# A change to a kernel

A Trainium2 kernel in Tile for eight cores. Each change is traced through the code before it is run; then its result is given, and at the end why.

## The inputs

From the reference program:

~~~python
kernel_name = 'mk_flamingo_gated_d1_seqx_r8_89dc6f'
~~~

The reference program's inputs, by name, type and shape, before any split over the cores:

~~~text
x: bfloat16 [8, 100, 256]
ctx_2048: bfloat16 [8, 1444, 256]
g_xattn: bfloat16 [1]
g_ffn: bfloat16 [1]
L0_xattn_Wq: bfloat16 [256, 2048]
L0_xattn_Wk: bfloat16 [256, 2048]
L0_xattn_Wv: bfloat16 [256, 2048]
L0_xattn_Wo: bfloat16 [2048, 256]
L0_ffn_gate_w: bfloat16 [64, 256]
L0_ffn_w_gate: bfloat16 [64, 176, 256]
L0_ffn_w_up: bfloat16 [64, 176, 256]
L0_ffn_w_down: bfloat16 [64, 256, 176]
L0_ffn_sh_gate: bfloat16 [352, 256]
L0_ffn_sh_up: bfloat16 [352, 256]
L0_ffn_sh_down: bfloat16 [256, 352]
~~~

## The kernel

This version passes the check below.

~~~python
import concourse.bass as bass
import concourse.tile as tile
from concourse import mybir
from concourse.masks import make_identity
F32 = mybir.dt.float32
BF16 = mybir.dt.bfloat16
ACT = mybir.ActivationFunctionType
ALU = mybir.AluOpType
AX = mybir.AxisListType
CORES = ("core_a", "core_b", "hbm")
S, D, NK, H, HD = 100, 256, 1444, 16, 128
E, F, EL, FS = 64, 176, 8, 352
CAP = 150
KT = 12
KLAST = NK - 11 * 128
GH = 4
GN = GH * S
FT = EL * F // 128
LO, HI = 1e-18, 1e18
SPLIT = ((0, 64), (64, 36))
def input_shard_spec():
    return {
        "x": (CORES, None, None),
        "ctx_2048": (CORES, None, None),
        "L0_ffn_w_gate": (CORES, None, None),
        "L0_ffn_w_up": (CORES, None, None),
        "L0_ffn_w_down": (CORES, None, None),
    }
def kernel(tc, ins, outs):
    nc = tc.nc
    out = outs[0]
    with (
        tc.sbuf_pool(name="big", bufs=1) as big,
        tc.sbuf_pool(name="work", bufs=2) as work,
        tc.psum_pool(name="ps_s", bufs=4) as ps_s,
        tc.psum_pool(name="ps_o", bufs=1) as ps_o,
        tc.psum_pool(name="ps_m", bufs=2) as ps_m,
    ):
        x_sb = big.tile([S, D], BF16, name="x_sb")
        ctx = big.tile([128, KT, D], BF16, name="ctx")
        ctx_d = ins["ctx_2048"][0]
        wq = [big.tile([128, 2, 512], BF16, name=f"wq{g}") for g in range(4)]
        wk = [big.tile([128, 2, 512], BF16, name=f"wk{g}") for g in range(4)]
        wv = big.tile([128, 2, H * HD], BF16, name="wv")
        wo = big.tile([128, H, D], BF16, name="wo")
        wq_d = ins["L0_xattn_Wq"][:, :].rearrange("(k p) n -> p k n", p=128)
        wk_d = ins["L0_xattn_Wk"][:, :].rearrange("(k p) n -> p k n", p=128)
        wv_d = ins["L0_xattn_Wv"][:, :].rearrange("(k p) n -> p k n", p=128)
        wo_d = ins["L0_xattn_Wo"][:, :].rearrange("(h p) n -> p h n", p=128)
        def cols(g):
            return slice(g * 512, (g + 1) * 512)
        def ctx_load(eng, a, b):
            eng.dma_start(ctx[:, a:b, :], ctx_d[a * 128 : b * 128, :].rearrange("(k p) d -> p k d", p=128))
        ones = big.tile([128, 512], BF16, name="ones")
        nc.vector.memset(ones[:], 1.0)
        nc.vector.memset(ctx[32:64, 11, :], 0.0)
        nc.vector.memset(ctx[64:128, 11, :], 0.0)
        nc.sync.dma_start(x_sb[:], ins["x"][0])
        nc.scalar.dma_start(wk[0][:], wk_d[:, :, cols(0)])
        nc.sync.dma_start(wq[0][:], wq_d[:, :, cols(0)])
        ctx_load(nc.scalar, 0, 4)
        ctx_load(nc.sync, 4, 8)
        ctx_load(nc.sync, 8, 11)
        nc.sync.dma_start(ctx[0:KLAST, 11, :], ctx_d[11 * 128 : NK, :])
        for g in range(1, 4):
            nc.sync.dma_start(wk[g][:], wk_d[:, :, cols(g)])
            nc.sync.dma_start(wq[g][:], wq_d[:, :, cols(g)])
            if g == 1:
                gsc = big.tile([128, 2], BF16, name="gsc")
                nc.sync.dma_start(gsc[:, 0:1], ins["g_xattn"][:].unsqueeze(0).to_broadcast([128, 1]))
                nc.sync.dma_start(gsc[:, 1:2], ins["g_ffn"][:].unsqueeze(0).to_broadcast([128, 1]))
                nc.sync.dma_start(wv[:, :, 0:1024], wv_d[:, :, 0:1024])
                nc.sync.dma_start(wo[:, 0:8, :], wo_d[:, 0:8, :])
        nc.sync.dma_start(wv[:, :, 1024:2048], wv_d[:, :, 1024:2048])
        nc.sync.dma_start(wo[:, 8:16, :], wo_d[:, 8:16, :])
        gw = big.tile([E, D], BF16, name="gw")
        nc.sync.dma_start(gw[:], ins["L0_ffn_gate_w"][:, :])
        wg = big.tile([128, FT, D], BF16, name="wg")
        wu = big.tile([128, FT, D], BF16, name="wu")
        wd = big.tile([128, 2, EL * F], BF16, name="wd")
        nc.sync.dma_start(
            wg[:], ins["L0_ffn_w_gate"][:, :, :].rearrange("e f d -> (e f) d").rearrange("(p t) d -> p t d", t=FT)
        )
        nc.sync.dma_start(
            wu[:], ins["L0_ffn_w_up"][:, :, :].rearrange("e f d -> (e f) d").rearrange("(p t) d -> p t d", t=FT)
        )
        for m in range(2):
            nc.sync.dma_start(
                wd[:, m, :].rearrange("p (e f) -> p e f", e=EL),
                ins["L0_ffn_w_down"][:, m * 128 : (m + 1) * 128, :].rearrange("e p f -> p e f"),
            )
        shg = big.tile([128, 3, D], BF16, name="shg")
        shu = big.tile([128, 3, D], BF16, name="shu")
        shd = big.tile([128, 2, FS], BF16, name="shd")
        for t, nm in ((shg, "L0_ffn_sh_gate"), (shu, "L0_ffn_sh_up")):
            nc.sync.dma_start(t[:, 0:2, :], ins[nm][0:256, :].rearrange("(k p) d -> p k d", p=128))
            nc.sync.dma_start(t[0:96, 2, :], ins[nm][256:352, :])
        nc.sync.dma_start(shd[:], ins["L0_ffn_sh_down"][:, :].rearrange("(k p) f -> p k f", p=128))
        mhalf = big.tile([S, 1], F32, name="mhalf")
        nc.gpsimd.memset(mhalf[:], -0.5)
        idf = big.tile([128, 128], F32, name="idf")
        make_identity(nc, idf[:])
        idb = big.tile([128, 128], BF16, name="idb")
        nc.vector.tensor_copy(idb[:], idf[:])
        onef = big.tile([128, 1], F32, name="onef")
        nc.vector.memset(onef[:], 1.0)
        pre = big.tile([1, 1], F32, name="pre")
        nc.scalar.activation(pre[:], onef[0:1, :], ACT.Exp)
        ctxT = big.tile([128, 2, KT * 128], BF16, name="ctxT")
        qkT = big.tile([128, 2, H * S], BF16, name="qkT")
        wgT = big.tile([128, 2, EL * F], BF16, name="wgT")
        wuT = big.tile([128, 2, EL * F], BF16, name="wuT")
        wdT = big.tile([128, FT, D], BF16, name="wdT")
        shgT = big.tile([128, 2, FS], BF16, name="shgT")
        shuT = big.tile([128, 2, FS], BF16, name="shuT")
        shdT = big.tile([128, 3, D], BF16, name="shdT")
        gwT = big.tile([128, 2, E], F32, name="gwT")
        xT_all = [big.tile([128, 8, 2 * n], BF16, name=f"xT_all{i}") for i, (_, n) in enumerate(SPLIT)]
        w_all = big.tile([EL, 8, 2 * S], BF16, name="w_all")
        y_all = [big.tile([128, 8, 2 * n], BF16, name=f"y_all{i}") for i, (_, n) in enumerate(SPLIT)]
        fin_all = big.tile([S, 8, D], BF16, name="fin_all")
        xT_own = [big.tile([128, 2 * n], BF16, name=f"xT_own{i}") for i, (_, n) in enumerate(SPLIT)]
        wT_own = big.tile([E, 2 * S], BF16, name="wT_own")
        y_own = [big.tile([128, 8, 2 * n], BF16, name=f"y_own{i}") for i, (_, n) in enumerate(SPLIT)]
        fin_own = big.tile([S, D], BF16, name="fin_own")
        x1 = big.tile([S, D], F32, name="x1")
        lall = big.tile([S, H], F32, name="lall")
        rall = big.tile([S, H], F32, name="rall")
        wba = [big.tile([128, 8 * n], BF16, name=f"wba{i}") for i, (_, n) in enumerate(SPLIT)]
        wkT = [big.tile([128, GH, D], BF16, name=f"wkT{i}") for i in range(2)]
        pbuf = [big.tile([128, KT, GN], BF16, name=f"pbuf{i}") for i in range(2)]
        def layernorm(src, dst, meanwhile=None):
            st = work.tile([S, 6], F32, name="bnst")
            mv = work.tile([S, 2], F32, name="bnmv")
            rs = work.tile([S, 1], F32, name="bnrs")
            nc.vector.bn_stats(st[:], src)
            nc.vector.bn_aggr(mv[:], st[:])
            nc.vector.tensor_scalar(rs[:], mv[:, 1:2], 1e-5, None, ALU.add)
            nc.gpsimd.tensor_tensor(rs[:], rs[:], mhalf[:], ALU.pow)
            if meanwhile:
                meanwhile()
            nc.vector.tensor_scalar(dst, src, mv[:, 0:1], rs[:], ALU.subtract, ALU.mult)
        def mtile(shape, dt, name):
            return ps_m.tile(shape, dt, name=name, tag="m")
        def stile(shape, dt, name):
            return ps_s.tile(shape, dt, name=name, tag="s")
        cc_cm = tc.collective(
            replica_groups=[list(range(8))],
            shared_outs=[xT_all[0][:], xT_all[1][:], w_all[:], y_all[0][:], y_all[1][:], fin_all[:]],
            sems=7,
        )
        cpv, cps = nc.vector.tensor_copy, nc.scalar.copy
        ORDER = {mybir.EngineType.PE, mybir.EngineType.Activation, mybir.EngineType.DVE}
        with cc_cm as cc:
            xn = big.tile([S, D], BF16, name="xn")
            layernorm(x_sb[:], xn[:])
            for p in pbuf:
                nc.gpsimd.memset(p[32:64, 11, :], 0.0)
                nc.gpsimd.memset(p[64:128, 11, :], 0.0)
            emat = big.tile([EL, 128], BF16, name="emat")
            nc.gpsimd.memset(emat[:], 1.0)
            nc.gpsimd.affine_select(
                out=emat[:], in_=emat[:], pattern=[[1, 128]], compare_op=ALU.is_ge, fill=0.0, base=0,
                channel_multiplier=-16,
            )
            nc.gpsimd.affine_select(
                out=emat[:], in_=emat[:], pattern=[[-1, 128]], compare_op=ALU.is_ge, fill=0.0, base=15,
                channel_multiplier=16,
            )
            one8 = big.tile([EL, 8], F32, name="one8")
            nc.vector.memset(one8[:], 1.0)
            tri = big.tile([S, S], BF16, name="tri")
            nc.gpsimd.memset(tri[:], 1.0)
            nc.gpsimd.affine_select(
                out=tri[:], in_=tri[:], pattern=[[1, S]], compare_op=ALU.is_ge, fill=0.0, base=0,
                channel_multiplier=-1,
            )
            tg = big.tile([128, 2], F32, name="tg")
            xnT = big.tile([128, 2, S], BF16, name="xnT")
            qT = [None] * 4
            def warm(n):
                for _ in range(n):
                    pt = stile([128, 512], F32, "pwarm")
                    nc.tensor.matmul(pt[:], ones[:, 0:128], ones[:], start=True, stop=True)
            def fill(n):
                pt = ps_o.tile([128, 512], F32, name="pfill", tag="ot0")
                for _ in range(n):
                    nc.tensor.matmul(pt[:], ones[:, 0:128], ones[:], start=True, stop=True)
            def xn_tr():
                pt = mtile([128, 2, 128], BF16, "ptx")
                for k in range(2):
                    nc.tensor.transpose(pt[:, k, 0:S], xn[:, k * 128 : (k + 1) * 128], idb[0:S, 0:S])
                cpv(xnT[:], pt[:, :, 0:S])
            def prep_w(g, cp=cpv):
                pw = mtile([128, 8, 128], BF16, "pw")
                for j in range(GH):
                    for k in range(2):
                        nc.tensor.transpose(pw[:, j * 2 + k, :], wk[g][:, k, j * HD : (j + 1) * HD], idb[:])
                cp(wkT[g % 2][:], pw[:].rearrange("p (j k) d -> p j (k d)", k=2))
            def prep_q(g):
                qT[g] = work.tile([128, GN], BF16, name="qT")
                step = 2 if g == 0 else GH
                for j0 in range(0, GH, step):
                    pq = mtile([128, GN], F32, "pq")
                    for j in range(j0, j0 + step):
                        for k in range(2):
                            nc.tensor.matmul(
                                pq[:, j * S : (j + 1) * S], wq[g][:, k, j * HD : (j + 1) * HD], xnT[:, k, :],
                                start=(k == 0), stop=(k == 1),
                            )
                    c = slice(j0 * S, (j0 + step) * S)
                    (cps if j0 else cpv)(qT[g][:, c], pq[:, c])
            def prep_k(g, k, cp=cpv):
                pk = mtile([128, GN], F32, "pk")
                for j in range(GH):
                    nc.tensor.matmul(
                        pk[:, j * S : (j + 1) * S], wkT[g % 2][:, j, k * 128 : (k + 1) * 128],
                        qT[g][:, j * S : (j + 1) * S], start=True, stop=True,
                    )
                cp(qkT[:, k, g * GN : (g + 1) * GN], pk[:])
            def ctx_tr(c, cp):
                pt = stile([128, 8, 128], BF16, "ptc")
                for j in range(4):
                    kt = c * 4 + j
                    for k in range(2):
                        nc.tensor.transpose(pt[:, k * 4 + j, :], ctx[:, kt, k * 128 : (k + 1) * 128], idb[:])
                cp(ctxT[:, :, c * 512 : (c + 1) * 512], pt[:].rearrange("p (k j) c -> p k (j c)", k=2))
            def score(g, kt):
                sc = stile([128, 512], F32, "sc")
                r = 128 if kt < 11 else KLAST
                for k in range(2):
                    nc.tensor.matmul(
                        sc[:, 0:GN], ctxT[:, k, kt * 128 : (kt + 1) * 128],
                        qkT[:, k, g * GN : (g + 1) * GN], start=(k == 0), stop=(k == 1),
                    )
                nc.scalar.activation(pbuf[g % 2][0:r, kt, :], sc[0:r, 0:GN], ACT.Exp, scale=HD**-0.5)
            ots = {}
            def pv(g, kt):
                if kt == 0:
                    ots[g] = [ps_o.tile([128, 512], F32, name=f"ot{m}") for m in range(2)]
                for m in range(2):
                    nc.tensor.matmul(
                        ots[g][m][:, 0:GN], ctx[:, kt, m * 128 : (m + 1) * 128], pbuf[g % 2][:, kt, :],
                        start=(kt == 0), stop=(kt == KT - 1),
                    )
            s6s, dgs, rls, oTs, uTs = {}, {}, {}, {}, {}
            def den_sum(g):
                p = pbuf[g % 2]
                s6 = work.tile([128, 6, GN], BF16, name="s6", bufs=1)
                nc.vector.tensor_add(s6[:], p[:, 0:6, :], p[:, 6:12, :])
                nc.vector.tensor_add(s6[:, 0:3, :], s6[:, 0:3, :], s6[:, 3:6, :])
                nc.vector.tensor_add(s6[:, 3, :], s6[:, 0, :], s6[:, 1, :])
                nc.vector.tensor_add(s6[:, 4, :], s6[:, 2, :], s6[:, 3, :])
                s6s[g] = s6
            def den_a(g):
                s6 = s6s[g]
                hs = slice(g * GH, (g + 1) * GH)
                pl = mtile([S, GH], F32, "pl")
                for j in range(GH):
                    nc.tensor.matmul(
                        pl[:, j : j + 1], s6[:, 4, j * S : (j + 1) * S], ones[:, 0:1], start=True, stop=True
                    )
                cpv(lall[:, hs], pl[:])
                nc.vector.reciprocal(rall[:, hs], lall[:, hs])
                dg = work.tile([S, GH, S], BF16, name="dg")
                nc.vector.tensor_mul(
                    dg[:], idb[0:S, 0:S].unsqueeze(1).to_broadcast([S, GH, S]),
                    rall[:, hs].unsqueeze(2).to_broadcast([S, GH, S]),
                )
                dgs[g] = dg
            def den_b(g):
                dg = dgs[g]
                pr = mtile([128, GN], F32, "pr")
                nc.tensor.matmul(
                    pr[:], ones[0:S, 0:128], dg[:].rearrange("p j q -> p (j q)"), start=True, stop=True
                )
                rls[g] = work.tile([128, GN], F32, name="rl")
                cps(rls[g][:], pr[:])
            def evict_o(g):
                oTs[g] = [work.tile([128, GN], BF16, name=f"oT{m}") for m in range(2)]
                step = 2 if g == 3 else GH
                for j0 in range(0, GH, step):
                    c = slice(j0 * S, (j0 + step) * S)
                    cpv(oTs[g][0][:, c], ots[g][0][:, c])
                    cps(oTs[g][1][:, c], ots[g][1][:, c])
            def u_mm(g):
                uTs[g] = work.tile([128, GN], BF16, name="uT")
                step = 2 if g == 3 else GH
                for j0 in range(0, GH, step):
                    pu = mtile([128, GN], F32, "pu")
                    for j in range(j0, j0 + step):
                        h = g * GH + j
                        for m in range(2):
                            nc.tensor.matmul(
                                pu[:, j * S : (j + 1) * S], wv[:, m, h * HD : (h + 1) * HD],
                                oTs[g][m][:, j * S : (j + 1) * S], start=(m == 0), stop=(m == 1),
                            )
                    c = slice(j0 * S, (j0 + step) * S)
                    nc.vector.tensor_mul(uTs[g][:, c], pu[:, c], rls[g][:, c])
            def px_mm(g):
                px = mtile([S, D], F32, "px")
                for j in range(GH):
                    nc.tensor.matmul(
                        px[:], uTs[g][:, j * S : (j + 1) * S], wo[:, g * GH + j, :],
                        start=(j == 0), stop=(j == GH - 1),
                    )
                nc.vector.scalar_tensor_tensor(
                    x1[:], px[:], tg[0:S, 0:1], x_sb[:] if g == 0 else x1[:], ALU.mult, ALU.add
                )
            def tr_gu(src, dst, t0, cp):
                n = min(4, FT - t0)
                pt = stile([128, 2, 4, 128], BF16, "ptw")
                for j in range(n):
                    for k in range(2):
                        nc.tensor.transpose(pt[:, k, j, :], src[:, t0 + j, k * 128 : (k + 1) * 128], idb[:])
                cp(
                    dst[:, :, t0 * 128 : (t0 + n) * 128],
                    pt[:].rearrange("p k j c -> p k (j c)")[:, :, 0 : n * 128],
                )
            def tr_d(t0, cp):
                n = min(4, FT - t0)
                pt = stile([128, 4, 2, 128], BF16, "ptd")
                for j in range(n):
                    for k in range(2):
                        nc.tensor.transpose(
                            pt[:, j, k, :], wd[:, k, :].rearrange("p (c t) -> p c t", t=FT)[:, :, t0 + j], idb[:]
                        )
                cp(wdT[:, t0 : t0 + n, :], pt[:, 0:n, :, :].rearrange("p j k d -> p j (k d)"))
            def tr_sh(src, dst, cp):
                pt = stile([128, 2, 512], BF16, "pts")
                for j in range(3):
                    r = 128 if j < 2 else 96
                    for k in range(2):
                        nc.tensor.transpose(
                            pt[:, k, j * 128 : j * 128 + r], src[0:r, j, k * 128 : (k + 1) * 128], idb[0:r, 0:r]
                        )
                cp(dst[:], pt[:, :, 0:FS])
            def tr_shd(cp):
                pt = stile([128, 3, 256], BF16, "pts2")
                for j in range(3):
                    r = 128 if j < 2 else 96
                    for k in range(2):
                        nc.tensor.transpose(
                            pt[0:r, j, k * 128 : (k + 1) * 128], shd[:, k, j * 128 : j * 128 + r], idb[:]
                        )
                cp(shdT[:, 0:2, :], pt[:, 0:2, :])
                cp(shdT[0:96, 2, :], pt[0:96, 2, :])
            def tr_gw(cp):
                pg = mtile([128, 2, E], BF16, "pg")
                for k in range(2):
                    nc.tensor.transpose(pg[:, k, :], gw[:, k * 128 : (k + 1) * 128], idb[0:E, 0:E])
                cp(gwT[:], pg[:])
            with tc.manual_schedule(engines=ORDER):
                warm(6)
                prep_w(0, cps)
                xn_tr()
                prep_q(0)
                ctx_tr(0, cps)
                prep_k(0, 0)
                prep_k(0, 1, cps)
                ctx_tr(1, cpv)
                for kt in range(4):
                    score(0, kt)
                prep_w(1)
                score(0, 4)
                score(0, 5)
                ctx_tr(2, cpv)
                score(0, 6)
                score(0, 7)
                prep_q(1)
                score(0, 8)
                score(0, 9)
                prep_k(1, 0)
                score(0, 10)
                score(0, 11)
                prep_k(1, 1)
                nc.scalar.activation(tg[:], gsc[:], ACT.Tanh)
                for g in range(4):
                    for i in range(6):
                        if g < 3:
                            score(g + 1, 2 * i)
                            score(g + 1, 2 * i + 1)
                        if i == 0 and g == 3:
                            tr_gw(cps)
                            tr_gu(wg, wgT, 0, cps)
                        if i == 0 and g > 0:
                            u_mm(g - 1)
                        pv(g, 2 * i)
                        pv(g, 2 * i + 1)
                        if i == 0:
                            if g < 2:
                                prep_w(g + 2)
                            den_sum(g)
                        if i == 1 and g > 0:
                            px_mm(g - 1)
                        if i == 2 and g < 2:
                            prep_q(g + 2)
                        if i == 3 and g < 2:
                            prep_k(g + 2, 0)
                        if i == 3:
                            den_a(g)
                        if i == 4:
                            if g < 2:
                                prep_k(g + 2, 1)
                            den_b(g)
                        if g == 3 and i == 5:
                            ok = work.tile([S, H], F32, name="ok")
                            cnt = work.tile([S, 1], F32, name="cnt")
                            nc.vector.tensor_scalar(ok[:], lall[:], LO, None, ALU.is_ge)
                            nc.vector.scalar_tensor_tensor(
                                ok[:], lall[:], HI, ok[:], ALU.is_le, ALU.mult, accum_out=cnt[:]
                            )
                            pc = mtile([1, 1], F32, "pc")
                            nc.tensor.matmul(pc[:], cnt[:], onef[0:S, :], start=True, stop=True)
                            flag = work.tile([1, 1], mybir.dt.int32, name="flag")
                            nc.vector.tensor_scalar(flag[:], pc[:], -1.0, float(S * H), ALU.mult, ALU.add)
                    evict_o(g)
                tr_gu(wg, wgT, 4, cps)
                u_mm(3)
                tr_gu(wg, wgT, 8, cpv)
                px_mm(3)
                tr_gu(wu, wuT, 0, cps)
                tr_gu(wu, wuT, 8, cps)
                tr_d(0, cps)
                fv = nc.values_load(flag[:], min_val=0, max_val=S * H)
                with tc.If(fv > 0):
                    cpv(x1[:], x_sb[:])
                    with tc.For_i(0, H, 1) as h:
                        srow = work.tile([S, 3, 482], F32, name="srow", bufs=1)
                        prow = work.tile([S, NK], BF16, name="prow", bufs=1)
                        mx = work.tile([S, 4], F32, name="mx")
                        for c in range(3):
                            w = 482 if c < 2 else NK - 964
                            sc = stile([128, 512], F32, "scx")
                            for k in range(2):
                                nc.tensor.matmul(
                                    sc[0:S, 0:w], qkT[:, k, bass.ds(h * S, S)],
                                    ctxT[:, k, c * 482 : c * 482 + w], start=(k == 0), stop=(k == 1),
                                )
                            cpv(srow[:, c, 0:w], sc[0:S, 0:w])
                        sflat = srow[:].rearrange("p c n -> p (c n)")[:, 0:NK]
                        nc.vector.reduce_max(mx[:, 0:1], sflat, axis=AX.X)
                        nc.vector.tensor_scalar(mx[:, 1:2], mx[:, 0:1], -(HD**-0.5), None, ALU.mult)
                        nc.scalar.activation(
                            prow[:], sflat, ACT.Exp, scale=HD**-0.5, bias=mx[:, 1:2], accum_out=mx[:, 2:3]
                        )
                        nc.vector.reciprocal(mx[:, 3:4], mx[:, 2:3])
                        px_ = pbuf[0]
                        for k0 in range(0, KT, 6):
                            pt = stile([128, 8, 128], BF16, "ptp")
                            for kt in range(k0, k0 + 6):
                                r = 128 if kt < 11 else KLAST
                                nc.tensor.transpose(
                                    pt[0:r, kt - k0, 0:S], prow[:, kt * 128 : kt * 128 + r], idb[0:S, 0:S]
                                )
                            n = 6 if k0 == 0 else 5
                            cpv(px_[:, k0 : k0 + n, 0:S], pt[:, 0:n, 0:S])
                            if n == 5:
                                cpv(px_[0:KLAST, 11, 0:S], pt[0:KLAST, 5, 0:S])
                        oT = work.tile([128, 2, S], BF16, name="oTx", bufs=1)
                        for m in range(2):
                            po = mtile([128, S], F32, "pox")
                            for kt in range(KT):
                                r = 128 if kt < 11 else KLAST
                                nc.tensor.matmul(
                                    po[:], ctx[0:r, kt, m * 128 : (m + 1) * 128], px_[0:r, kt, 0:S],
                                    start=(kt == 0), stop=(kt == KT - 1),
                                )
                            cpv(oT[:, m, :], po[:])
                        pu = mtile([128, S], F32, "pux")
                        for m in range(2):
                            nc.tensor.matmul(
                                pu[:], wv[:, m, bass.ds(h * HD, HD)], oT[:, m, :], start=(m == 0), stop=(m == 1)
                            )
                        uT = work.tile([128, S], BF16, name="uTx", bufs=1)
                        cpv(uT[:], pu[:])
                        px = mtile([S, D], F32, "pxz")
                        nc.tensor.matmul(px[:], uT[:], wo[:, bass.ds(h, 1), :], start=True, stop=True)
                        dx = work.tile([S, D], F32, name="dxx", bufs=1)
                        nc.vector.tensor_scalar(dx[:], px[:], mx[:, 3:4], tg[0:S, 0:1], ALU.mult, ALU.mult)
                        nc.vector.tensor_add(x1[:], x1[:], dx[:])
                xn2 = big.tile([S, D], F32, name="xn2")
                layernorm(x1[:], xn2[:], lambda: tr_gu(wu, wuT, 4, cpv))
                tr_sh(shg, shgT, cps)
                tr_sh(shu, shuT, cps)
                xnf = big.tile([128, 2, S], F32, name="xnf")
                pt = mtile([128, 2, 128], F32, "ptx2")
                for k in range(2):
                    nc.tensor.transpose(pt[:, k, 0:S], xn2[:, k * 128 : (k + 1) * 128], idf[0:S, 0:S])
                tr_d(4, cps)
                for hf, (t0, n) in enumerate(SPLIT):
                    cpv(xT_own[hf][:].rearrange("p (k t) -> p k t", k=2), pt[:, :, t0 : t0 + n])
                    cc.remote_dma_broadcast_einops(
                        xT_all[hf][:], xT_own[hf][:], remote_sem=cc.sems[0 if hf == 0 else 6], repeat="R p f -> S p R f"
                    )
                cpv(xnf[:], pt[:, :, 0:S])
                fill(1)
                plg = mtile([S, E], F32, "plg")
                for k in range(2):
                    nc.tensor.matmul(plg[:], xnf[:, k, :], gwT[:, k, :], start=(k == 0), stop=(k == 1))
                lg = big.tile([S, E], F32, name="lg")
                cpv(lg[:], plg[:])
                top = big.tile([S, 8], F32, name="top")
                nc.vector.max(top[:], lg[:])
                nmax = big.tile([S, 1], F32, name="nmax")
                nc.vector.tensor_scalar(nmax[:], top[:, 0:1], -1.0, None, ALU.mult)
                ex = big.tile([S, E], F32, name="ex")
                zs = big.tile([S, 1], F32, name="zs")
                nc.scalar.activation(ex[:], lg[:], ACT.Exp, bias=nmax[:], accum_out=zs[:])
                nc.scalar.activation(pre[:], onef[0:1, :], ACT.Silu)
                nc.vector.memset(top[:, 6:8], 3.0e38)
                rest = big.tile([S, E], F32, name="rest")
                nc.vector.match_replace(rest[:], top[:], lg[:], -3.0e38)
                msk = big.tile([S, E], BF16, name="msk")
                nc.vector.tensor_tensor(msk[:], rest[:], lg[:], ALU.not_equal)
                em = big.tile([S, E], F32, name="em")
                ts = big.tile([S, 1], F32, name="ts")
                nc.vector.scalar_tensor_tensor(em[:], ex[:], 1.0, msk[:], ALU.mult, ALU.mult, accum_out=ts[:])
                den = big.tile([S, 1], F32, name="den")
                nc.vector.scalar_tensor_tensor(den[:], zs[:], 1e-20, ts[:], ALU.mult, ALU.add)
                rden = big.tile([S, 1], F32, name="rden")
                nc.vector.reciprocal(rden[:], den[:])
                wgt = big.tile([S, E], F32, name="wgt")
                nc.vector.tensor_scalar(wgt[:], em[:], rden[:], 1e-30, ALU.mult, ALU.max)
                nc.vector.tensor_mul(wgt[:], wgt[:], msk[:])
                def route_send():
                    pwt = mtile([E, 256], F32, "pwt")
                    nc.tensor.transpose(pwt[:, 0:S], wgt[:], idf[0:S, 0:S])
                    nc.tensor.matmul(pwt[:, 128 : 128 + S], msk[:], tri[:], start=True, stop=True)
                    cpv(
                        wT_own[:].rearrange("e (i t) -> e i t", i=2),
                        pwt[:].rearrange("e (i t) -> e i t", i=2)[:, :, 0:S],
                    )
                    cc.remote_dma_broadcast_einops(
                        w_all[:], wT_own[:], remote_sem=cc.sems[1], rearrange="R (S e) t -> S e R t"
                    )
                hsh = big.tile([128, 3, S], BF16, name="hsh")
                psh = [ps_o.tile([128, 512], F32, name=f"psh{i}", tag=f"ot{i}") for i in range(2)]
                def pgu(j):
                    o = 0 if j < 2 else 2
                    return psh[j // 2][:, (j - o) * 2 * S : (j - o + 1) * 2 * S].rearrange("p (i t) -> p i t", i=2)
                def shared_mm(j):
                    r = 128 if j < 2 else 96
                    for i, wt in enumerate((shgT, shuT)):
                        for hf, (t0, n) in enumerate(SPLIT):
                            for k in range(2):
                                nc.tensor.matmul(
                                    pgu(j)[0:r, i, t0 : t0 + n], wt[:, k, j * 128 : j * 128 + r],
                                    xT_own[hf][:, k * n : (k + 1) * n], start=(k == 0), stop=(k == 1),
                                )
                def shared_ev(j):
                    r = 128 if j < 2 else 96
                    sg = work.tile([128, S], BF16, name="sgs")
                    nc.scalar.activation(sg[0:r, :], pgu(j)[0:r, 0, :], ACT.Silu)
                    nc.vector.tensor_mul(hsh[0:r, j, :], pgu(j)[0:r, 1, :], sg[0:r, :])
                z = big.tile([S, D], F32, name="z")
                def shared_down():
                    pz = mtile([S, D], F32, "pz")
                    for j in range(3):
                        r = 128 if j < 2 else 96
                        nc.tensor.matmul(pz[:], hsh[0:r, j, :], shdT[0:r, j, :], start=(j == 0), stop=(j == 2))
                    nc.vector.scalar_tensor_tensor(z[:], pz[:], tg[0:S, 1:2], x1[:], ALU.mult, ALU.add)
                cc.wait_inc(cc.sems[0], 16, acquire=[xT_all[0][:]])
                cc.wait_inc(cc.sems[6], 16, acquire=[xT_all[1][:]])
                cum = big.tile([EL, 8], F32, name="cum")
                thr = big.tile([EL, 8], F32, name="thr")
                wkeep = [big.tile([EL, 8, n], BF16, name=f"wkeep{i}") for i, (_, n) in enumerate(SPLIT)]
                xv = [t[:].rearrange("p r (k t) -> p r k t", k=2) for t in xT_all]
                def v(ap):
                    return ap.rearrange("p (r t) -> p r t", r=8)
                h0a = [big.tile([128, FT, 8 * n], BF16, name=f"h0a{i}") for i, (_, n) in enumerate(SPLIT)]
                gu = {}
                def gate_up(hf, ft):
                    gate_up_mm(hf, ft)
                    gate_up_ev(hf, ft)
                def gate_up_mm(hf, ft):
                    t0, n = SPLIT[hf]
                    N = 8 * n
                    fs = slice(ft * 128, (ft + 1) * 128)
                    pg_ = stile([128, 512], F32, "pg_")
                    pu_ = stile([128, 512], F32, "pu_")
                    for dst, wt in ((pg_, wgT), (pu_, wuT)):
                        for k in range(2):
                            nc.tensor.matmul(
                                v(dst[:, 0:N]), wt[:, k, fs], xv[hf][:, :, k, :],
                                start=(k == 0), stop=(k == 1),
                            )
                    gu[hf, ft] = (pg_, pu_)
                def gate_up_ev(hf, ft):
                    N = 8 * SPLIT[hf][1]
                    pg_, pu_ = gu.pop((hf, ft))
                    sg = work.tile([128, 512], BF16, name="sg", bufs=3)
                    nc.scalar.activation(sg[:, 0:N], pg_[:, 0:N], ACT.Silu)
                    nc.vector.tensor_mul(h0a[hf][:, ft, :], pu_[:, 0:N], sg[:, 0:N])
                def weights_count():
                    cc.wait_inc(cc.sems[1], 16, acquire=[w_all[:]])
                    cnt8 = w_all[:, :, 2 * S - 1]
                    nc.vector.tensor_tensor_scan(cum[:], one8[:], cnt8, 0.0, ALU.mult, ALU.add)
                    nc.vector.scalar_tensor_tensor(thr[:], cnt8, float(CAP), cum[:], ALU.add, ALU.subtract)
                def weights_keep(hf):
                    t0, n = SPLIT[hf]
                    nc.vector.tensor_tensor(
                        wkeep[hf][:], w_all[:, :, S + t0 : S + t0 + n],
                        thr[:].unsqueeze(2).to_broadcast([EL, 8, n]), ALU.is_le,
                    )
                    nc.vector.tensor_mul(wkeep[hf][:], wkeep[hf][:], w_all[:, :, t0 : t0 + n])
                def weights_spread(hf):
                    n = SPLIT[hf][1]
                    pb = mtile([128, 512], F32, "pb")
                    nc.tensor.matmul(
                        pb[:, 0 : 8 * n], emat[:], wkeep[hf][:].rearrange("e r t -> e (r t)"),
                        start=True, stop=True,
                    )
                    cps(wba[hf][:], pb[:, 0 : 8 * n])
                h1s, yps = {}, {}
                def weigh(hf, ft):
                    N = 8 * SPLIT[hf][1]
                    h1s[hf, ft] = work.tile([128, 512], BF16, name="h1", bufs=6)
                    nc.vector.tensor_mul(h1s[hf, ft][:, 0:N], h0a[hf][:, ft, :], wba[hf][:])
                def down(hf, ft):
                    N = 8 * SPLIT[hf][1]
                    if ft == 0:
                        yps[hf] = [ps_o.tile([128, 512], F32, name=f"yps{m}", tag=f"ot{m}") for m in range(2)]
                    for m in range(2):
                        nc.tensor.matmul(
                            yps[hf][m][:, 0:N], wdT[:, ft, m * 128 : (m + 1) * 128], h1s[hf, ft][:, 0:N],
                            start=(ft == 0), stop=(ft == FT - 1),
                        )
                def y_send(hf):
                    N = 8 * SPLIT[hf][1]
                    yo = y_own[hf][:].rearrange("p r (m t) -> p r m t", m=2)
                    cpv(yo[:, :, 0, :], v(yps[hf][0][:, 0:N]))
                    cps(yo[:, :, 1, :], v(yps[hf][1][:, 0:N]))
                    cc.remote_dma_broadcast_einops(
                        y_all[hf][:], y_own[hf][:], remote_sem=cc.sems[2 + hf], rearrange="R p S f -> S p R f"
                    )
                def acc_y(hf):
                    t0, n = SPLIT[hf]
                    acc = mtile([S, D], F32, "acc")
                    cc.wait_inc(cc.sems[2 + hf], 16, acquire=[y_all[hf][:]])
                    yv = y_all[hf][:].rearrange("p r (m t) -> p r m t", m=2)
                    for m in range(2):
                        for r in range(8):
                            nc.tensor.matmul(
                                acc[t0 : t0 + n, m * 128 : (m + 1) * 128], yv[:, r, m, :], idb[:],
                                start=(r == 0), stop=(r == 7),
                            )
                    nc.vector.scalar_tensor_tensor(
                        fin_own[t0 : t0 + n, :], acc[t0 : t0 + n, :], tg[t0 : t0 + n, 1:2], z[t0 : t0 + n, :],
                        ALU.mult, ALU.add,
                    )
                    cc.remote_dma_broadcast_einops(
                        fin_all[t0 : t0 + n, :, :], fin_own[t0 : t0 + n, :], remote_sem=cc.sems[4 + hf],
                        repeat="R p f -> S p R f",
                    )
                    cc.wait_inc(cc.sems[4 + hf], 16, acquire=[fin_all[t0 : t0 + n, :, :]])
                    nc.sync.dma_start(
                        out[:, t0 : t0 + n, :].rearrange("r p f -> p r f"), fin_all[t0 : t0 + n, :, :]
                    )
                fill(1)
                for j in range(3):
                    shared_mm(j)
                for ft in range(FT):
                    gate_up_mm(0, ft)
                    if ft == 1:
                        route_send()
                        gate_up_ev(0, 0)
                    if ft >= 1:
                        gate_up_ev(0, ft)
                    if ft == 2:
                        tr_shd(cps)
                    if ft == 3:
                        tr_d(8, cps)
                    if ft == 4:
                        weights_count()
                        weights_keep(0)
                        weights_keep(1)
                    if ft == 6:
                        weights_spread(0)
                        weights_spread(1)
                    if 7 <= ft <= 9:
                        shared_ev(ft - 7)
                    if ft >= 8:
                        weigh(0, ft - 8)
                weigh(0, 3)
                for ft in range(FT):
                    if ft + 4 < FT:
                        weigh(0, ft + 4)
                    down(0, ft)
                    if ft == 3:
                        shared_down()
                y_send(0)
                for ft in range(FT + 3):
                    if ft < FT:
                        gate_up(1, ft)
                        weigh(1, ft)
                    if ft >= 3:
                        down(1, ft - 3)
                    if ft == 6:
                        acc_y(0)
                y_send(1)
                acc_y(1)
~~~

## The check

Each version is built for the chip and then run in the instruction-level simulator with its race detector on. The run must end, and the outputs must be finite and agree with the reference within bounds. A version can fail by a data race, a semaphore race, a deadlock, NaN or inf, wrong values, a read of memory that it has not written, or a refusal by the build. The simulator fills memory that was never written with NaN and refuses most reads of bytes that still belong to an earlier tile. Tile gives a tile its slot at its first write; tiles of one tag take their slots in the order in which the code first writes them, while other ready work may be reordered; a deadlock over slots is found when the kernel is built.

## Change 1, to the kernel above

~~~diff
--- before.py
+++ after.py
@@ -191,11 +191,13 @@
                 for k in range(2):
                     nc.tensor.transpose(pt[:, k, 0:S], xn[:, k * 128 : (k + 1) * 128], idb[0:S, 0:S])
                 cpv(xnT[:], pt[:, :, 0:S])
-            def prep_w(g, cp=cpv):
+            def prep_w(g, cp=cpv, mid=None):
                 pw = mtile([128, 8, 128], BF16, "pw")
                 for j in range(GH):
                     for k in range(2):
                         nc.tensor.transpose(pw[:, j * 2 + k, :], wk[g][:, k, j * HD : (j + 1) * HD], idb[:])
+                    if mid and j == 1:
+                        mid()
                 cp(wkT[g % 2][:], pw[:].rearrange("p (j k) d -> p j (k d)", k=2))
             def prep_q(g):
                 qT[g] = work.tile([128, GN], BF16, name="qT")
@@ -209,7 +211,7 @@
                                 start=(k == 0), stop=(k == 1),
                             )
                     c = slice(j0 * S, (j0 + step) * S)
-                    (cps if j0 else cpv)(qT[g][:, c], pq[:, c])
+                    cpv(qT[g][:, c], pq[:, c])
             def prep_k(g, k, cp=cpv):
                 pk = mtile([128, GN], F32, "pk")
                 for j in range(GH):
@@ -313,10 +315,14 @@
                 for j in range(n):
                     for k in range(2):
                         nc.tensor.transpose(pt[:, k, j, :], src[:, t0 + j, k * 128 : (k + 1) * 128], idb[:])
-                cp(
-                    dst[:, :, t0 * 128 : (t0 + n) * 128],
-                    pt[:].rearrange("p k j c -> p k (j c)")[:, :, 0 : n * 128],
-                )
+                def ev(cp):
+                    cp(
+                        dst[:, :, t0 * 128 : (t0 + n) * 128],
+                        pt[:].rearrange("p k j c -> p k (j c)")[:, :, 0 : n * 128],
+                    )
+                if cp is None:
+                    return ev
+                ev(cp)
             def tr_d(t0, cp):
                 n = min(4, FT - t0)
                 pt = stile([128, 4, 2, 128], BF16, "ptd")
@@ -325,7 +331,11 @@
                         nc.tensor.transpose(
                             pt[:, j, k, :], wd[:, k, :].rearrange("p (c t) -> p c t", t=FT)[:, :, t0 + j], idb[:]
                         )
-                cp(wdT[:, t0 : t0 + n, :], pt[:, 0:n, :, :].rearrange("p j k d -> p j (k d)"))
+                def ev(cp):
+                    cp(wdT[:, t0 : t0 + n, :], pt[:, 0:n, :, :].rearrange("p j k d -> p j (k d)"))
+                if cp is None:
+                    return ev
+                ev(cp)
             def tr_sh(src, dst, cp):
                 pt = stile([128, 2, 512], BF16, "pts")
                 for j in range(3):
@@ -351,29 +361,28 @@
                     nc.tensor.transpose(pg[:, k, :], gw[:, k * 128 : (k + 1) * 128], idb[0:E, 0:E])
                 cp(gwT[:], pg[:])
             with tc.manual_schedule(engines=ORDER):
-                warm(6)
-                prep_w(0, cps)
-                xn_tr()
+                warm(5)
+                prep_w(0, cps, xn_tr)
                 prep_q(0)
-                ctx_tr(0, cps)
-                prep_k(0, 0)
-                prep_k(0, 1, cps)
-                ctx_tr(1, cpv)
+                ctx_tr(0, cpv)
+                prep_k(0, 0, cps)
+                prep_k(0, 1)
+                ctx_tr(1, cps)
                 for kt in range(4):
                     score(0, kt)
                 prep_w(1)
                 score(0, 4)
                 score(0, 5)
                 ctx_tr(2, cpv)
+                prep_q(1)
                 score(0, 6)
                 score(0, 7)
-                prep_q(1)
+                prep_k(1, 0)
                 score(0, 8)
                 score(0, 9)
-                prep_k(1, 0)
+                prep_k(1, 1)
                 score(0, 10)
                 score(0, 11)
-                prep_k(1, 1)
                 nc.scalar.activation(tg[:], gsc[:], ACT.Tanh)
                 for g in range(4):
                     for i in range(6):
@@ -420,6 +429,7 @@
                 tr_gu(wg, wgT, 8, cpv)
                 px_mm(3)
                 tr_gu(wu, wuT, 0, cps)
+                ev_wu4 = tr_gu(wu, wuT, 4, None)
                 tr_gu(wu, wuT, 8, cps)
                 tr_d(0, cps)
                 fv = nc.values_load(flag[:], min_val=0, max_val=S * H)
@@ -480,7 +490,7 @@
                         nc.vector.tensor_scalar(dx[:], px[:], mx[:, 3:4], tg[0:S, 0:1], ALU.mult, ALU.mult)
                         nc.vector.tensor_add(x1[:], x1[:], dx[:])
                 xn2 = big.tile([S, D], F32, name="xn2")
-                layernorm(x1[:], xn2[:], lambda: tr_gu(wu, wuT, 4, cpv))
+                layernorm(x1[:], xn2[:], lambda: ev_wu4(cpv))
                 tr_sh(shg, shgT, cps)
                 tr_sh(shu, shuT, cps)
                 xnf = big.tile([128, 2, S], F32, name="xnf")
@@ -494,7 +504,7 @@
                         xT_all[hf][:], xT_own[hf][:], remote_sem=cc.sems[0 if hf == 0 else 6], repeat="R p f -> S p R f"
                     )
                 cpv(xnf[:], pt[:, :, 0:S])
-                fill(1)
+                tr_shd(cpv)
                 plg = mtile([S, E], F32, "plg")
                 for k in range(2):
                     nc.tensor.matmul(plg[:], xnf[:, k, :], gwT[:, k, :], start=(k == 0), stop=(k == 1))
@@ -502,6 +512,7 @@
                 cpv(lg[:], plg[:])
                 top = big.tile([S, 8], F32, name="top")
                 nc.vector.max(top[:], lg[:])
+                ev_wd8 = tr_d(8, None)
                 nmax = big.tile([S, 1], F32, name="nmax")
                 nc.vector.tensor_scalar(nmax[:], top[:, 0:1], -1.0, None, ALU.mult)
                 ex = big.tile([S, E], F32, name="ex")
@@ -510,6 +521,7 @@
                 nc.scalar.activation(pre[:], onef[0:1, :], ACT.Silu)
                 nc.vector.memset(top[:, 6:8], 3.0e38)
                 rest = big.tile([S, E], F32, name="rest")
+                ev_wd8(cpv)
                 nc.vector.match_replace(rest[:], top[:], lg[:], -3.0e38)
                 msk = big.tile([S, E], BF16, name="msk")
                 nc.vector.tensor_tensor(msk[:], rest[:], lg[:], ALU.not_equal)
@@ -599,11 +611,12 @@
                     nc.vector.scalar_tensor_tensor(thr[:], cnt8, float(CAP), cum[:], ALU.add, ALU.subtract)
                 def weights_keep(hf):
                     t0, n = SPLIT[hf]
-                    nc.vector.tensor_tensor(
+                    eng = nc.vector if hf == 0 else nc.gpsimd
+                    eng.tensor_tensor(
                         wkeep[hf][:], w_all[:, :, S + t0 : S + t0 + n],
                         thr[:].unsqueeze(2).to_broadcast([EL, 8, n]), ALU.is_le,
                     )
-                    nc.vector.tensor_mul(wkeep[hf][:], wkeep[hf][:], w_all[:, :, t0 : t0 + n])
+                    eng.tensor_tensor(wkeep[hf][:], wkeep[hf][:], w_all[:, :, t0 : t0 + n], ALU.mult)
                 def weights_spread(hf):
                     n = SPLIT[hf][1]
                     pb = mtile([128, 512], F32, "pb")
@@ -657,9 +670,9 @@
                     nc.sync.dma_start(
                         out[:, t0 : t0 + n, :].rearrange("r p f -> p r f"), fin_all[t0 : t0 + n, :, :]
                     )
-                fill(1)
                 for j in range(3):
                     shared_mm(j)
+                fill(1)
                 for ft in range(FT):
                     gate_up_mm(0, ft)
                     if ft == 1:
@@ -667,19 +680,14 @@
                         gate_up_ev(0, 0)
                     if ft >= 1:
                         gate_up_ev(0, ft)
-                    if ft == 2:
-                        tr_shd(cps)
-                    if ft == 3:
-                        tr_d(8, cps)
+                    if 1 <= ft <= 3:
+                        shared_ev(ft - 1)
                     if ft == 4:
                         weights_count()
                         weights_keep(0)
                         weights_keep(1)
                     if ft == 6:
                         weights_spread(0)
-                        weights_spread(1)
-                    if 7 <= ft <= 9:
-                        shared_ev(ft - 7)
                     if ft >= 8:
                         weigh(0, ft - 8)
                 weigh(0, 3)
@@ -689,6 +697,8 @@
                     down(0, ft)
                     if ft == 3:
                         shared_down()
+                    if ft == 6:
+                        weights_spread(1)
                 y_send(0)
                 for ft in range(FT + 3):
                     if ft < FT:
~~~

### Trace

1. Hunks in order.
- `prep_w` gains `mid`, called after j == 1. Tag "m" (2 slots): `pw` and `ptx` interleave.
- `prep_q` evicts both halves with `cpv`.
- `tr_gu` and `tr_d` can return a deferred `ev`. Tag "s" (4 slots).
- Opening schedule: `warm(5)`, `xn_tr` passed as `mid`, copy engines swapped, `prep_q(1)` and `prep_k(1, ...)` moved earlier.
- `ev_wu4` opened before the `tc.If`, evicted inside `layernorm`.
- One `fill(1)` replaced by `tr_shd(cpv)`; `tr_d(8, None)` and `ev_wd8(cpv)` placed in the routing code.
- `weights_keep(1)` goes to GpSimd.
- The later `fill(1)` moves from before the `shared_mm` loop to after it. Tag "ot0", 1 slot.
- `shared_ev` moves to ft 1..3; the old `tr_shd` and `tr_d(8)` calls go.
- `weights_spread(1)` moves into the first down loop at ft == 6.

2. Can `mid` starve tag "m"? `pw` takes one slot at its first transpose and `ptx` the other after four transposes. TensorE then finishes `pw`. `cpv(xnT[:], ...)` frees `ptx`, and `cp(wkT[g % 2][:], ...)` on ScalarE frees `pw`. The two `pq` tiles of `prep_q(0)` follow, needing exactly those slots. Neither copy depends on later TensorE work. `pw` is 8*128*2 = 2048 bytes, one bank, as before. Two slots suffice.

3. Opening order. Is anything read before it is written? `prep_k(0, 0, cps)` reads `wkT[0]` and `qT[0]`, both evicted earlier. `prep_q(1)` reads `wq[1]` and `xnT`; `prep_k(1, 0)` reads `wkT[1]`, written by `prep_w(1)` several lines above. `qT` has `bufs=2`, and groups 0 and 1 take the two. Each "m" tile is evicted before the next two are needed. `score(0, kt)` starts after both `prep_k(0, ...)` copies and needs `ctxT` chunks 0 and 1 for kt 0..7, chunk 2 for kt 8..11; `ctx_tr(2, cpv)` still precedes `score(0, 8)`. The order holds.

4. The deferred `ev_wu4`. Its "s" tile is written before `tc.If(fv > 0)` and read after, so it holds one of four slots across the branch. Inside, "scx" and "ptp" are evicted one after another by `cpv`, so they can live in the three remaining slots if slots come from a free pool. Before the branch, `tr_gu(wu, wuT, 8, cps)` and `tr_d(0, cps)` free theirs. The closure captures `dst`, `t0`, `n` and `pt` of its own call, with n = min(4, 11 - 4) = 4. No line here blocks.

5. `tr_shd(cpv)` and `ev_wd8`. FT = 8*176//128 = 11, so `tr_d(8, None)` has n = 3 and writes `wdT[:, 8:11, :]`. `shd` and `wd` are loaded by DMAs at the top. Between the transposes and `ev_wd8(cpv)` no other "s" tile opens. VectorE order is `nc.vector.max`, the `nmax` scale, the memset of `top`, `ev_wd8`, `match_replace`, and none of these needs later TensorE work. `shdT` and `wdT` are complete before `shared_down` and `down`.

6. GpSimd `weights_keep(1)`. The operands `w_all`, `thr` and `wkeep[1]` are in SBUF, which avoids the PSUM ban. `thr` comes from VectorE in `weights_count`, and Tile orders that edge. The two GpSimd instructions both cover partitions 0..7. The Trainium skill's GPSIMD engine page gives partitions 0..15 to one core, so the warning about different Q7 cores does not bite, and Tile adds its wait anyway. Whether that engine takes `is_le` with mixed bf16 and fp32 the Trainium skill does not say.

7. The moved `fill(1)`. Its body is `pt = ps_o.tile([128, 512], F32, name="pfill", tag="ot0")`, then a matmul into `pt`. The pool is `ps_o` with `bufs=1`. `psh` is built with `tag=f"ot{i}"`, so `psh[0]` also lives in "ot0". Who writes that slot first now? `shared_mm(0)` does, through `pgu(0)`, which is `psh[j // 2]` = `psh[0]`; `shared_mm(1)` writes `psh[0]` too, and `shared_mm(2)` writes `psh[1]`. Then `pfill` asks for "ot0". Before the change `pfill` came first, had no reader, and was released after its own matmul.

8. What frees `psh[0]`? Its last readers are in `shared_ev(1)`: the `ACT.Silu` on `pgu(1)` and the `tensor_mul` into `hsh`. The new loop runs `shared_ev(ft - 1)` for ft 1..3, so `shared_ev(0)` is at ft = 1 and `shared_ev(1)` at ft = 2.

First trips by hand. TensorE: `shared_mm(0..2)`, `pfill`, `gate_up_mm(0, 0)`, `gate_up_mm(0, 1)`, the two `route_send` instructions, `gate_up_mm(0, 2)`. ScalarE: Silu of `gate_up_ev(0, 0)`, of `gate_up_ev(0, 1)`, of `shared_ev(0)`, of `gate_up_ev(0, 2)`, of `shared_ev(1)`. The first ScalarE item reads `pg_`, written by `gate_up_mm(0, 0)`, which stands behind `pfill` on TensorE.

9. Could the order bend? The code sits inside `with tc.manual_schedule(engines=ORDER)`, and ORDER holds PE, Activation and DVE, so these three streams keep the written order. The PE reorder window in the skill's TensorE page lets only LDWEIGHTS pass; MATMULs stay in program order. The cycle is therefore: `pfill` waits for the release of `psh[0]`; that waits for `shared_ev(1)`; that follows `gate_up_ev(0, 0)` on ScalarE; that waits for `gate_up_mm(0, 0)`; that follows `pfill` on TensorE. With one slot for "ot0" no alternative bank exists.

10. Remaining places, briefly. `weights_spread(1)` at ft == 6 of the down loop writes `wba[1]` before `weigh(1, 0)` reads it. Its `pb` needs an "m" slot while `pz` from ft == 3 is already drained. `shared_down` at ft == 3 of the same loop comes after all three `shared_ev` calls. Nothing further arises there.

11. Weighing. Step 6 leaves a small legality doubt, and step 4 relies on free-pool allocation. The cycle of step 9 depends on neither data nor timing: one buffer, a waiter ahead of the work that frees it, and pinned queues. The forecast is that the build's slot scheduling finds the deadlock at `pfill`, before any simulation.

Verdict before the run: it deadlocks (chance of passing: 3 in 100).

### Result

The version was refused by the build.

~~~text
AssertionError: tensor_tensor on nc.gpsimd: is_le with in0 dt.bfloat16, in1 dt.float32 and out dt.bfloat16 has no Pool-engine datapath: with a floating-point out the Pool engine runs only pow, or add, subtract and mult on floating-point inputs (neuron-cc: NCC_IBIR766 "the Pool engine only supports pow/add/subtract/mult for float TensorTensor", or NCC_IXCG966 / NCC_IXCG083 when in0 is a 32- or 64-bit integer); use nc.vector.tensor_tensor
~~~

## Trying a fix

The message names `is_le` on `nc.gpsimd` with bf16 in0 (`w_all`), fp32 in1 (`thr`) and bf16 out (`wkeep[1]`). With a floating-point out, Pool runs only pow, add, subtract and mult. The line `eng = nc.vector if hf == 0 else nc.gpsimd` set it off; step 6 only doubted it. The comparison must return to VectorE; the `ALU.mult` on bf16 operands is allowed and can stay on GpSimd. Other printed Pool tensor_tensor calls use `ALU.pow`. This refusal hides the cycle of steps 7 to 9: `pfill` needs the only "ot0" slot while `psh[0]` awaits `shared_ev(1)`, behind work that needs `gate_up_mm(0, 0)`. `warm(1)` there issues the same matmul on tag "s", keeping its new place; returning `fill(1)` ahead of the loop would undo the move.

~~~diff
--- before.py
+++ after.py
@@ -613,5 +613,5 @@
                     t0, n = SPLIT[hf]
                     eng = nc.vector if hf == 0 else nc.gpsimd
-                    eng.tensor_tensor(
+                    nc.vector.tensor_tensor(
                         wkeep[hf][:], w_all[:, :, S + t0 : S + t0 + n],
                         thr[:].unsqueeze(2).to_broadcast([EL, 8, n]), ALU.is_le,
@@ -673,5 +673,5 @@
                 for j in range(3):
                     shared_mm(j)
-                fill(1)
+                warm(1)
                 for ft in range(FT):
                     gate_up_mm(0, ft)
~~~

VectorE accepts this comparison, as in the passing kernel, and the Pool product is on the permitted list. `pwarm` has no reader, so its "s" slot is free after its own matmul; the four tiles of `gate_up_mm(0, 0)` and `gate_up_mm(0, 1)` then fit the four slots. `yps` takes "ot0" after `shared_ev(1)`. The main risk left is the `ev_wu4` tile, which holds one "s" slot across the branch and its loop; three remain for "scx" and "ptp". Chance of passing: 86 in 100.

The patched version deadlocked.

~~~text
concourse.bass_interp.DeadlockException: Deadlock detected!
Tile scx_977 (needed by I-960, BassTileConditionalBlock from kernel.py::436) is waiting for a slot of tag 's' of pool 'ps_s' (bufs=4); only 1 of that tag's slots is held (by ptw_919), but this control-flow block can't start until as many are free as its body uses.
If the tiles on a line above must be live at the same time, raise bufs= for their tag or give some of them another tag.
Core 0, ins I-1053, InstBNStats from kernel.py::136 deadlocked waiting for instruction I-1048, InstTensorTensor from kernel.py::491 to complete in instruction I-1053
Core 0, ins I-1053, InstBNStats from kernel.py::136 deadlocked waiting for instruction I-961, InstTensorCopy from kernel.py::437 to complete in instruction I-1053
[cut]
~~~

### A second try, on top of the first

The build passed, so both first cures held as far as seen; this deadlock was hidden behind the refusal. The message (cut at its end) says the conditional block waits for tag "s": `scx_977` needs a slot, and `ptw_919` holds one of four. `ev_wu4 = tr_gu(wu, wuT, 4, None)` set it off: its tile is written before `tc.If(fv > 0)` and freed by `ev_wu4(cpv)` inside the later `layernorm`, whose `bn_stats` waits for the block. The body writes three "scx" and two "ptp" tiles per pass, and the block starts only when all the "s" slots its body uses are free, against step 4. The deferred tile needs a slot that the body never uses. "m" serves "pox", "pux" and "pxz"; "ot0" is idle from `evict_o(3)` to `psh[0]`. Its 2048 bytes fit that bank. `tr_d(8, None)` crosses no branch.

~~~diff
--- before.py
+++ after.py
@@ -312,5 +312,8 @@
             def tr_gu(src, dst, t0, cp):
                 n = min(4, FT - t0)
-                pt = stile([128, 2, 4, 128], BF16, "ptw")
+                if cp is None:
+                    pt = ps_o.tile([128, 2, 4, 128], BF16, name="ptw", tag="ot0")
+                else:
+                    pt = stile([128, 2, 4, 128], BF16, "ptw")
                 for j in range(n):
                     for k in range(2):
~~~

At the branch all four "s" slots can drain, since every other `ptw` and `ptd` tile is evicted before it. The held tile sits in "ot0", whose former tile is read out by `evict_o(3)` and whose next one, `psh[0]`, is first written after `ev_wu4(cpv)`. No bank is added. What remains is a tile live across the branch, correct only if its release is tracked past the block, and faults later in the kernel that this one hid. Chance of passing: 88 in 100.

The patched version passed the check.

The run confirms the three hunks together; none was tested alone, and no chip ran it. The patch cures both faults the runs showed. It gives up the Pool comparison for `hf == 1`; the Pool product and early transposes stay. `fill` is now uncalled and could go. The second try's "The build passed" is false: a slot deadlock is found when the kernel is built.

## Why change 1 failed

The refusal comes from Pool's limits: where the output is floating point, a comparison is not among the operations that it runs as `tensor_tensor`, whatever memory the operands are in. Before the change both halves of `weights_keep` ran on VectorE. The assertion fires as `weights_keep(1)` is traced, before the scheduling done on leaving the tile context, so it hid any slot fault.

The second fault is one of slots across control flow. Tile schedules a conditional as one unit, and it cannot start until its tags have as many free slots as its body uses for the tiles first written in it. A tile written before the block and last read after it, on an engine whose order is pinned as VectorE's is here by `ORDER`, keeps its slot throughout, and its reader waits for the block. Before the change `tr_gu(wu, wuT, 4, cpv)` wrote and evicted its tile after the block, inside `layernorm`, so "s" was free to drain. The held tile must use a tag that the body leaves alone, or be evicted first, or its tag must have a slot beyond those that the body uses.

On a chip. The build refuses this version, so no program exists and nothing reaches a chip.

The trace in hindsight. Step 11 forecast a slot deadlock at `pfill`; the build refused the Pool comparison first. Step 6 reached the deciding line, and step 11 reduced it to "a small legality doubt". The operand types were printed, and the kernel's other GpSimd `tensor_tensor` uses `ALU.pow` on F32, so nothing printed vouched for `is_le` there. The doubt should have weighed more.

Step 4 went wrong in "No line here blocks": it counted the three slots left beside the tile of `ev_wu4` and took slots inside the branch one at a time. The first try's run shows that the block needs its "s" slots free before it starts.

Steps 7 to 9 give a cycle that the printed lines support, but no run showed it: the build first stopped at the refusal, and the first try had already put `warm(1)`, in tag "s", in the place of `fill(1)`. The patched version keeps that line, so it lacks the cycle.

To carry over. When an elementwise instruction moves to GpSimd, check its operation and all three dtypes against what Pool accepts, not only that its operands avoid PSUM. When a tile is made to live across a conditional block, check that the block's body does not need its slot: the block starts only when all the slots that it uses for tiles first written in it are free.
